# Thinning the semaphore waits in the attention half of the pipelined step on the Scalar, Tensor and Vector engines

A Trainium2 kernel in raw Bass, reviewed for correctness before it was run.

## The reference

~~~python
import numpy as np
import jax
import jax.numpy as jnp
def _softmax(x, axis=-1):
    return jax.nn.softmax(x, axis=axis)
def _gelu(x):
    return jax.nn.gelu(x, approximate=True)
def _silu(x):
    return jax.nn.silu(x)
def _sigmoid(x):
    return jax.nn.sigmoid(x)
def _layernorm(x, axis=-1, eps=1e-05):
    m = jnp.mean(x, axis=axis, keepdims=True)
    v = jnp.var(x, axis=axis, keepdims=True)
    return (x - m) / jnp.sqrt(v + eps)
def _scatter_add(tgt, idx, src, axis=0):
    return tgt.at[idx].add(src)
def _segment_sum(src, seg, n):
    return jax.ops.segment_sum(src, seg, n)
kernel_name = 'mk_metaformer_d1_conv_nchw512_r2_ff7dfa'
def setup_inputs(seed: int=0):
    np.random.seed(seed)
    _w = jnp.asarray
    def _rec_inputs():
        import jax
        import jax.numpy as jnp
        _gk = jax.random.key(seed)
        x = 7.22e-05 + 1 * jax.random.normal(jax.random.fold_in(_gk, 1), (4, 256, 32, 32), jnp.float32)
        return x
    x = _rec_inputs()
    def _L0_conv_setup():
        import jax, jax.numpy as jnp
        import numpy as np
        from jax import lax
        NUM_HEADS = 4
        NUM_GROUPS = 32
        EPS = 1e-05
        def group_norm(x, gamma, beta):
            b, c, t = x.shape
            xg = x.reshape(b, NUM_GROUPS, c // NUM_GROUPS, t)
            mu = jnp.mean(xg, axis=(2, 3), keepdims=True)
            var = jnp.var(xg, axis=(2, 3), keepdims=True)
            xg = (xg - mu) * lax.rsqrt(var + EPS)
            x = xg.reshape(b, c, t)
            return x * gamma[None, :, None] + beta[None, :, None]
        def conv1d_same(x, w, b):
            k = w.shape[-1]
            left = (k - 1) // 2
            right = k - 1 - left
            y = lax.conv_general_dilated(x, w, window_strides=(1,), padding=[(left, right)], dimension_numbers=('NCH', 'OIH', 'NCH'))
            return y + b[None, :, None]
        def qkv_attention(qkv):
            ch = qkv.shape[1] // 3
            q, k, v = jnp.split(qkv, 3, axis=1)
            scale = float(ch) ** (-0.25)
            w = jnp.einsum('bct,bcs->bts', q * scale, k * scale)
            w = jax.nn.softmax(w.astype(jnp.float32), axis=-1).astype(qkv.dtype)
            return jnp.einsum('bts,bcs->bct', w, v)
        key = jax.random.key(seed)
        ks = jax.random.split(key, 5)
        B, C, H, W = (4, 256, 32, 32)
        x = jax.random.normal(ks[0], (B, C, H, W), dtype=jnp.float32)
        gn_gamma = jnp.ones((C,), dtype=jnp.float32)
        gn_beta = jnp.zeros((C,), dtype=jnp.float32)
        qkv_w = jax.random.normal(ks[1], (3 * C, C, C // 16), dtype=jnp.float32) * 0.02
        qkv_b = jax.random.normal(ks[2], (3 * C,), dtype=jnp.float32) * 0.02
        proj_w = jax.random.normal(ks[3], (C, C, 5), dtype=jnp.float32) * 0.02
        proj_b = jax.random.normal(ks[4], (C,), dtype=jnp.float32) * 0.02
        return {'x': x, 'gn_gamma': gn_gamma, 'gn_beta': gn_beta, 'qkv_w': qkv_w, 'qkv_b': qkv_b, 'proj_w': proj_w, 'proj_b': proj_b}
    _L0_conv_all = _L0_conv_setup()
    _L0_conv_in = {k: v for k, v in _L0_conv_all.items() if k in ('gn_gamma', 'gn_beta', 'qkv_w', 'qkv_b', 'proj_w', 'proj_b')}
    del _L0_conv_all
    def _L0_ffn_setup():
        import jax, jax.numpy as jnp
        import numpy as np
        MARK_AX = 0
        OPCODE_BASE = 16
        OP_SHL = OPCODE_BASE + 23
        OP_SHR = OPCODE_BASE + 24
        ALU_LO = 32
        ALU_HI = 40
        AX_CARRY_LO = 48
        OUTPUT_LO = 64
        OUTPUT_HI = 72
        B, SEQ, D = (8, 16384, 256)
        key = jax.random.key(seed)
        ks = jax.random.split(key, 6)
        x = jax.random.uniform(ks[0], (B, SEQ, D), dtype=jnp.float32) * 0.4
        mark = (jax.random.uniform(ks[1], (B, SEQ)) < 0.75).astype(jnp.float32)
        op_sel = jax.random.randint(ks[2], (B, SEQ), 0, 3)
        lo = jax.random.randint(ks[3], (B, SEQ), 0, 16)
        hi = jax.random.randint(ks[4], (B, SEQ), 0, 16)
        sa = jax.random.randint(ks[5], (B, SEQ), 0, 16)
        oh = lambda idx: jax.nn.one_hot(idx, 16, dtype=jnp.float32)
        x = x.at[..., MARK_AX].set(mark)
        x = x.at[..., OP_SHL].set((op_sel == 1).astype(jnp.float32))
        x = x.at[..., OP_SHR].set((op_sel == 2).astype(jnp.float32))
        x = x.at[..., ALU_LO:ALU_LO + 16].set(oh(lo))
        x = x.at[..., ALU_HI:ALU_HI + 16].set(oh(hi))
        x = x.at[..., AX_CARRY_LO:AX_CARRY_LO + 16].set(oh(sa))
        return {'x_bd': x}
    _L0_ffn_all = _L0_ffn_setup()
    _L0_ffn_in = {k: v for k, v in _L0_ffn_all.items() if k in ()}
    del _L0_ffn_all
    return {'x': x, 'L0_conv_gn_gamma': _L0_conv_in['gn_gamma'], 'L0_conv_gn_beta': _L0_conv_in['gn_beta'], 'L0_conv_qkv_w': _L0_conv_in['qkv_w'], 'L0_conv_qkv_b': _L0_conv_in['qkv_b'], 'L0_conv_proj_w': _L0_conv_in['proj_w'], 'L0_conv_proj_b': _L0_conv_in['proj_b']}
def reference(x, L0_conv_gn_gamma, L0_conv_gn_beta, L0_conv_qkv_w, L0_conv_qkv_b, L0_conv_proj_w, L0_conv_proj_b):
    import jax
    import jax.numpy as jnp
    def _L0_conv_ref(x, gn_gamma, gn_beta, qkv_w, qkv_b, proj_w, proj_b):
        import jax, jax.numpy as jnp
        import numpy as np
        from jax import lax
        NUM_HEADS = 4
        NUM_GROUPS = 32
        EPS = 1e-05
        def group_norm(x, gamma, beta):
            b, c, t = x.shape
            xg = x.reshape(b, NUM_GROUPS, c // NUM_GROUPS, t)
            mu = jnp.mean(xg, axis=(2, 3), keepdims=True)
            var = jnp.var(xg, axis=(2, 3), keepdims=True)
            xg = (xg - mu) * lax.rsqrt(var + EPS)
            x = xg.reshape(b, c, t)
            return x * gamma[None, :, None] + beta[None, :, None]
        def conv1d_same(x, w, b):
            k = w.shape[-1]
            left = (k - 1) // 2
            right = k - 1 - left
            y = lax.conv_general_dilated(x, w, window_strides=(1,), padding=[(left, right)], dimension_numbers=('NCH', 'OIH', 'NCH'))
            return y + b[None, :, None]
        def qkv_attention(qkv):
            ch = qkv.shape[1] // 3
            q, k, v = jnp.split(qkv, 3, axis=1)
            scale = float(ch) ** (-0.25)
            w = jnp.einsum('bct,bcs->bts', q * scale, k * scale)
            w = jax.nn.softmax(w.astype(jnp.float32), axis=-1).astype(qkv.dtype)
            return jnp.einsum('bts,bcs->bct', w, v)
        b, c = (x.shape[0], x.shape[1])
        spatial = x.shape[2:]
        t = int(np.prod(spatial))
        xf = x.reshape(b, c, t)
        qkv = conv1d_same(group_norm(xf, gn_gamma, gn_beta), qkv_w, qkv_b)
        qkv = qkv.reshape(b * NUM_HEADS, -1, t)
        h = qkv_attention(qkv)
        h = h.reshape(b, -1, t)
        h = conv1d_same(h, proj_w, proj_b)
        return (xf + h).reshape(b, c, *spatial)
    def _L0_ffn_ref(x_bd):
        import jax, jax.numpy as jnp
        import numpy as np
        MARK_AX = 0
        OPCODE_BASE = 16
        OP_SHL = OPCODE_BASE + 23
        OP_SHR = OPCODE_BASE + 24
        ALU_LO = 32
        ALU_HI = 40
        AX_CARRY_LO = 48
        OUTPUT_LO = 64
        OUTPUT_HI = 72
        B, SEQ, D = (8, 16384, 256)
        hot = x_bd > 0.5
        first16 = lambda off: jnp.argmax(hot[..., off:off + 16], axis=-1).astype(jnp.int32)
        lo = first16(ALU_LO)
        hi = first16(ALU_HI)
        sa = first16(AX_CARRY_LO)
        val = lo + 16 * hi
        shl = jnp.left_shift(val, sa) & 255
        shr = jnp.right_shift(val, sa)
        mark = hot[..., MARK_AX]
        is_shl = hot[..., OP_SHL]
        is_shr = jnp.logical_and(hot[..., OP_SHR], jnp.logical_not(is_shl))
        act_shl = jnp.logical_and(mark, is_shl)
        act_shr = jnp.logical_and(mark, is_shr)
        active = jnp.logical_or(act_shl, act_shr)
        res = jnp.where(act_shl, shl, jnp.where(act_shr, shr, 0))
        res = jnp.clip(res, 0, 255)
        rlo = res & 15
        rhi = res >> 4
        amp = 2.0 * active.astype(x_bd.dtype)
        add_lo = amp[..., None] * jax.nn.one_hot(rlo, 16, dtype=x_bd.dtype)
        add_hi = amp[..., None] * jax.nn.one_hot(rhi, 16, dtype=x_bd.dtype)
        out = x_bd.at[..., OUTPUT_LO:OUTPUT_LO + 16].add(add_lo)
        out = out.at[..., OUTPUT_HI:OUTPUT_HI + 16].add(add_hi)
        return out
    def _gn(v, G=32, eps=1e-05):
        B_, C_, H_, W_ = v.shape
        g = v.reshape(B_, G, C_ // G, H_, W_)
        m = jnp.mean(g, axis=(2, 3, 4), keepdims=True)
        s = jnp.var(g, axis=(2, 3, 4), keepdims=True)
        return ((g - m) / jnp.sqrt(s + eps)).reshape(v.shape)
    def _ln_c(v, eps=1e-06):
        m = jnp.mean(v, axis=1, keepdims=True)
        s = jnp.var(v, axis=1, keepdims=True)
        return (v - m) / jnp.sqrt(s + eps)
    def _ln_t(v, eps=1e-05):
        m = jnp.mean(v, axis=-1, keepdims=True)
        s = jnp.var(v, axis=-1, keepdims=True)
        return (v - m) / jnp.sqrt(s + eps)
    def _to_tokens(v):
        B_, C_, H_, W_ = v.shape
        return v.reshape(B_, C_, H_ * W_).transpose(0, 2, 1)
    def _from_tokens(t, like):
        B_, C_, H_, W_ = like.shape
        return t.transpose(0, 2, 1).reshape(B_, C_, H_, W_)
    x = x + _L0_conv_ref(_ln_c(x), L0_conv_gn_gamma, L0_conv_gn_beta, L0_conv_qkv_w, L0_conv_qkv_b, L0_conv_proj_w, L0_conv_proj_b)
    t = _to_tokens(x)
    t = t + _L0_ffn_ref(_ln_t(t))
    x = _from_tokens(t, x)
    return x
_drawn_inputs = setup_inputs
def setup_inputs(seed=0):
    import zlib
    import numpy as np
    out = dict(_drawn_inputs(seed))
    spreads = {'L0_conv_gn_gamma': (1.0, 0.553), 'L0_conv_gn_beta': (0.0, 0.1)}
    factors = {'L0_conv_qkv_b': 6.799, 'L0_conv_proj_b': 5.306}
    for name, (base, spread) in spreads.items():
        noise = np.random.default_rng([zlib.crc32(name.encode()), seed]).standard_normal(out[name].shape)
        drawn = base * np.exp(spread * noise) if base else spread * noise
        out[name] = jnp.asarray(drawn.astype(out[name].dtype))
    for name, factor in factors.items():
        out[name] = (out[name] * factor).astype(out[name].dtype)
    return out
~~~

## The kernel before

This version passed the check below.

Parts that the change does not touch are left out, as marked.

~~~python
from contextlib import ExitStack
import concourse.bass as bass
from concourse import mybir
F32 = mybir.dt.float32
F16 = mybir.dt.float16
I32 = mybir.dt.int32
ALU = mybir.AluOpType
ACT = mybir.ActivationFunctionType
X = mybir.AxisListType.X
ABSMAX = bass.bass_isa.ReduceOp.absmax
P = 128
NB, T, C = 4, 1024, 256
CT = C // P
HALF = T // 2
TAPS, PTAPS = 16, 5
PH_TAPS = TAPS // 2
PAIRS, TILES = 2, 3
STEPS = PAIRS * NB
D = 64
UNITS = 16
SLOTS = 18
SEQW = HALF + PH_TAPS
HW = HALF + 2
LEFT = 4
EXP23 = float(1 << 23)
PROB_BITS = 13
WK, UK, QK, PK = 13, 13, 14, 14
def build(nc, x_tok, w_qkv, b_qkv, gamma, beta, w_proj, b_proj, ident_in, group_in, ramp_in, out_tok):
    with ExitStack() as ctx:
        def sb(name, shape, dt):
            return ctx.enter_context(nc.sbuf_tensor(name, shape, dt))
        def ps(name, shape):
            return ctx.enter_context(nc.psum_tensor(name, shape, F32))
        def sem(name):
            return ctx.enter_context(nc.semaphore(name))
        W = sb("W", [P, TILES, 2, CT, 3, PH_TAPS, P], F16)
        U = sb("U", [P, 2, CT, NB, 3, SEQW], F16)
# ... lines 38 to 49 left out
        H = [sb(f"H{p}", [P, 2, NB, 2, HW], F16) for p in range(PAIRS)]
# ... lines 51 to 77 left out
        PWN = PAIRS * PTAPS * C
# ... lines 79 to 98 left out
        names = """par_in pads x_in0 x_in1 z_done zT_done gstat_done gmm_done ab_done eo_done diff_done uhi_done
            ulo_done ln_sq ln_var gn_var gn_sq ws_in0 ws_in1 ws_used wam_done war_done wsc_done wsum_done wsum_used whi_done
            bam_done bar_done conv_done m_done y0_done y1_done yam_done yar_done ysc_done
            s_done nb_done e_done pn_done t_done ph_done pl_done pv_done ht_done hs_done hh_done hl_done
            vt_done vh_done vl_done qk_hi qk_done pw_in pwam_done pwar_done pwsc_done pwhi_done pw_done
            xf_in0 xf_in1 xf_used zf_done base_done pj_done pj_used f_var f_sq o_sum zz_done o_done out_sent0 out_sent1
            c_a c_b c_g c_w c_u c_y c_s c_h c_k c_f c_p c_z""".split()
        S = {n: sem(n) for n in names}
        class Chain:
            def __init__(self, eng, name, run, per_run):
                self.eng, self.sem, self.start, self.per_run, self.n = eng, S[name], run * per_run, per_run, 0
            def done(self, ins):
                ins.then_inc(self.sem, 1)
                self.n += 1
            def wait(self):
                self.eng.wait_ge(self.sem, self.start + self.n)
            def step(self, ins):
                self.done(ins)
                self.wait()
            def end(self):
                assert self.n == self.per_run, (self.sem, self.n, self.per_run)
# ... lines 120 to 140 left out
        def is_int(v):
            return isinstance(v, int)
        def wait(eng, name, value):
            if not (is_int(value) and value <= 0):
                eng.wait_ge(S[name], value)
# ... lines 146 to 192 left out
        def _(pool):
            g = nc.gpsimd
            def weights(m):
                pool.wait_ge(S["wam_done"], m + 1)
                g.partition_all_reduce(amr[:, 0:1], am[:, 0:1], P, ABSMAX).then_inc(S["war_done"], 1)
                for c in range(CT):
                    wait(pool, "wsum_used", 2 * m + c)
                    pool.wait_ge(S[f"ws_in{c}"], 16 * (m + 1))
                    g.tensor_tensor(wsum, wst[:, c, 0], wst[:, c, 1], ALU.add).then_inc(S["wsum_done"], 1)
            def group_norm(b):
                pool.wait_ge(S["eo_done"], 4 * (b + 1))
                wait(pool, "ulo_done", 3 * b)
                for d in range(2):
                    g.tensor_tensor(diff[:, d, :, 0:SEQW - 1], eo[:, :, 1, d:d + SEQW - 1], eo[:, :, 0, 1:SEQW],
# ... lines 207 to 232 left out
            step(0, False, True)
            with pool.Fori(1, NB) as n:
                step(n, True, False)
            for m in range(3, 6):
                weights(m)
            pool.wait_ge(S["wsum_used"], 12)
            for p in range(PAIRS):
                for e in (0, HW - 1):
                    g.memset(H[p][:, :, :, :, e:e + 1].rearrange("p a b r w -> p (a b r) w"), 0.0).then_inc(S["pads"], 1)
            step(NB, True, False)
            with pool.Fori(NB + 1, STEPS) as n:
                step(n, True, False)
            amax(3 * STEPS - 1)
            pool.wait_ge(S["pwam_done"], 1)
            g.partition_all_reduce(amr[:, 3:4], am[:, 3:4], P, ABSMAX).then_inc(S["pwar_done"], 1)
            pool.wait_ge(S["pw_in"], 32)
            def out_sum(b):
                pool.wait_ge(S["zz_done"], 8 * (b + 1))
                if b >= 2:
                    pool.wait_ge(S[f"out_sent{b % 2}"], 16)
                g.tensor_tensor(ob[:, b % 2], x1, zz, ALU.add).then_inc(S["o_sum"], 1)
            for b in range(NB):
                pool.wait_ge(S["zf_done"], 8 * (b + 1))
                g.tensor_tensor(base[:, b % 2], base[:, b % 2], xf[:, b % 2], ALU.add).then_inc(S["c_z"], 1)
                pool.wait_ge(S["c_z"], b + 1)
                g.tensor_tensor(base[:, b % 2], base[:, b % 2], pbb[:, :].rearrange("p (o c) -> p o c", o=1)
                                .to_broadcast([P, 8, C]), ALU.add).then_inc(S["base_done"], 1)
                if b >= 1:
                    out_sum(b - 1)
            out_sum(NB - 1)
        @block.scalar
        def _(act):
            a = nc.scalar.activation
            def sqrt(asked, done, runs, width):
                act.wait_ge(S[asked], runs)
                a(nt[:, 1, 0:width], nt[:, 0, 0:width], ACT.Sqrt).then_inc(S[done], 1)
            def weights(m):
                j = m % 3
                act.wait_ge(S["wsc_done"], m + 1)
                if m >= 3:
                    act.wait_ge(S["conv_done"], 27 + 3 * j + 3)
                for c in range(CT):
                    a(W[:, j, 0, c, 1:3], wst[:, c], ACT.Copy, scale=wsc[:, 0, m:m + 1]).then_inc(S["whi_done"], 1)
                    act.wait_ge(S["wsum_done"], 2 * m + c + 1)
                    a(W[:, j, 0, c, 0], wsum, ACT.Copy, scale=wsc[:, 0, m:m + 1]).then_inc(S["whi_done"], 1)
            def group_norm(b):
                sqrt("gn_var", "gn_sq", b + 1, CT)
                act.wait_ge(S["ab_done"], b + 1)
                act.wait_ge(S["pads"], 2)
                wait(act, "ulo_done", 3 * b)
                for c, src in ((0, psS), (1, psT)):
                    for r in range(2):
                        a(eo[:, c, r, LEFT:LEFT + HALF], src[:, r * HALF:(r + 1) * HALF], ACT.Identity,
                          bias=ab[:, c, 1:2], scale=ab[:, c, 0:1]).then_inc(S["eo_done"], 1)
                act.wait_ge(S["eo_done"], 4 * (b + 1))
                a(U[:, 0, :, b, 0, 0:SEQW - 1], eo[:, :, 0, 1:SEQW], ACT.Copy).then_inc(S["uhi_done"], 1)
                for d in range(2):
                    act.wait_ge(S["diff_done"], 2 * b + d + 1)
                    a(U[:, 0, :, b, 1 + d, 0:SEQW - 1], diff[:, d, :, 0:SEQW - 1], ACT.Copy) \
                        .then_inc(S["uhi_done"], 1)
            def qk_hi(run, hd):
                act.wait_ge(S["ysc_done"], run + 1)
                a(stack[0:D, hd, 0, :], yqk[0:D, :], ACT.Copy, scale=ysc[0:D, 0:1]).then_inc(S["qk_hi"], 1)
                a(stack[D:P, hd, 1, :], yqk[D:P, :], ACT.Copy, scale=ysc[D:P, 0:1]).then_inc(S["qk_hi"], 1)
            def step(n, p, b, attn, conv, extra):
                k = n - 1
                for i in range(SLOTS):
                    if extra and i in EX0:
                        kind, e = EX0[i]
                        if kind == "ln":
                            sqrt("ln_var", "ln_sq", e + 1, 8)
                        if kind == "w":
                            weights(e)
                        if kind == "gn":
                            group_norm(e)
                    if attn and i == 0:
                        act.wait_ge(S["vt_done"], k + 1)
                        act.wait_ge(S["ysc_done"], 3 * k + 1)
                        vt = psT[:, :].rearrange("p (s h c) -> p s h c", s=8, h=2)
                        a(vT[:, :, 0, 0:D], vt[:, :, 0, :], ACT.Copy, scale=vscale[:, 0:1]).then_inc(S["vh_done"], 1)
                        a(vT[:, :, 1, D:P], vt[:, :, 1, :], ACT.Copy, scale=vscale[:, 0:1]).then_inc(S["vh_done"], 1)
                    if attn and 1 <= i <= UNITS:
                        u = i - 1
                        act.wait_ge(S["t_done"], 16 * k + u + 1)
                        wait(act, "pv_done", 4 * k + u // 4)
                        a(probT[:, 0, :, u % 4 * P:(u % 4 + 1) * P], psT[:, :].rearrange("p (s t) -> p s t", s=8),
                          ACT.Copy).then_inc(S["ph_done"], 1)
                    if attn and i < UNITS:
                        u, hd = i, i // 8
                        act.wait_ge(S["nb_done"], 16 * k + u + 1)
                        wait(act, "t_done", 16 * k + u)
                        a(prob, psS[:, :], ACT.Exp, bias=smx[:, 1:2], scale=esc[:, hd, 0:1],
                          accum_out=smx[:, 2:3]).then_inc(S["e_done"], 1)
                    if conv and i in (2, 8, 14):
                        j = i // 6
                        act.wait_ge(S["conv_done"], 9 * n + 3 * j + 1)
                        wait(act, "y1_done", 3 * n + j)
                        a(m_sb[:, :], bank[0][:, :], ACT.Identity, bias=qb[:, 3 * p + j:3 * p + j + 1],
                          scale=isc[:, 3 * p + j:3 * p + j + 1]).then_inc(S["m_done"], 1)
                    if attn and i == 1:
                        qk_hi(3 * k + 2, 1)
                    if conv and i == 13:
                        qk_hi(3 * n + 1, 0)
                    if attn and i in (5, 9, 13, 17):
                        gi = (i - 5) // 4
                        hd, r = gi // 2, gi % 2
                        R, O = D * hd, D * (1 - hd)
                        act.wait_ge(S["pv_done"], 4 * k + gi + 1)
                        a(hbuf[R:R + D, 0, :], psV[O:O + D, :], ACT.Copy, scale=2.0 ** -PROB_BITS) \
                            .then_inc(S["ht_done"], 1)
                        act.wait_ge(S["hs_done"], 4 * k + gi + 1)
                        a(H[pa(n, p)][R:R + D, 0, ba(n, b), r, 1:1 + HALF], hbuf[R:R + D, 1, :], ACT.Copy) \
                            .then_inc(S["hh_done"], 1)
            sqrt("ln_var", "ln_sq", 1, 8)
            weights(0)
            group_norm(0)
            step(0, 0, 0, False, True, True)
            with act.Fori(1, NB) as n:
                step(n, 0, n, True, True, False)
            for m in range(3, 6):
                weights(m)
            step(NB, 1, 0, True, True, False)
            with act.Fori(NB + 1, STEPS) as n:
                step(n, 1, n - NB, True, True, False)
            step(STEPS, 2, 0, True, False, False)
            act.wait_ge(S["pwsc_done"], 1)
            a(pw[:, 0].rearrange("p a k o -> p (a k o)"), pws, ACT.Copy, scale=pwsc[:, 0:1]).then_inc(S["pwhi_done"], 1)
            for b in range(NB):
                sqrt("f_var", "f_sq", b + 1, 8)
        @block.tensor
        def _(pe):
            mm, tr = nc.tensor.matmul, nc.tensor.transpose
            batch_reg = pe.alloc_register("batch")
            def fresh(b):
                if is_int(b):
                    return b
                pe.reg_mov(batch_reg, b)
                return pe.snap(batch_reg)
            def z_transpose(b):
                pe.wait_ge(S["z_done"], 8 * (b + 1))
                wait(pe, "eo_done", 4 * b)
                for i in range(8):
                    j, r = i // 2, i % 2
                    for c, dst in ((0, psS), (1, psT)):
                        last = tr(dst[:, r * HALF + j * P:r * HALF + (j + 1) * P], xs[:, b % 2, i, c * P:(c + 1) * P],
                                  ident[:, :])
                last.then_inc(S["zT_done"], 1)
            def group_mean(b):
                pe.wait_ge(S["gstat_done"], b + 1)
                mm(psV[:, 0:2 * CT], group[:, :], gs[:, :, 0:2].rearrange("p c k -> p k c"), start=True, stop=True) \
                    .then_inc(S["gmm_done"], 1)
            def step(n, p, b, attn, conv, extra):
                k = n - 1
                for i in range(SLOTS):
                    if extra and i in PE0:
                        (z_transpose if PE0[i][0] == "zT" else group_mean)(PE0[i][1])
                    if attn and i in (5, 9, 13, 17):
                        gi = (i - 5) // 4
                        hd = gi // 2
                        pe.wait_ge(S["pl_done"], 16 * k + 4 * gi + 4)
                        if gi == 0:
                            pe.wait_ge(S["vl_done"], 2 * k + 2)
                        wait(pe, "hs_done", 4 * k + gi)
                        for s in range(8):
                            for l in range(2):
                                last = mm(psV[:, :], vT[:, s, hd, :], probT[:, l, s, :], start=(s + l == 0),
                                          stop=(s + l == 8))
                        last.then_inc(S["pv_done"], 1)
                    if attn and 1 <= i <= UNITS:
                        u = i - 1
                        pe.wait_ge(S["pn_done"], 16 * k + u + 1)
                        if u == 0:
                            pe.wait_ge(S["vl_done"], 2 * k + 2)
                        else:
                            pe.wait_ge(S["pl_done"], 16 * k + u)
                        for s in range(8):
                            last = tr(psT[:, s * P:(s + 1) * P], prob[:, s * P:(s + 1) * P], ident[:, :])
                        last.then_inc(S["t_done"], 1)
                    if attn and i < UNITS:
                        u, hd = i, i // 8
                        if u % 8 == 0:
                            pe.wait_ge(S["qk_done"], 2 * k + hd + 1)
                        wait(pe, "e_done", 16 * k + u)
                        for h in range(2):
                            for l in range(2):
                                last = mm(psS[:, h * HALF:(h + 1) * HALF], stack[:, hd, 0, u % 8 * P:(u % 8 + 1) * P],
                                          stack[:, hd, 1 + l, h * HALF:(h + 1) * HALF], start=(l == 0), stop=(l == 1))
                        last.then_inc(S["s_done"], 1)
                    if conv:
                        q = i // 2
                        j, kind = q // 3, q % 3
                        if i % 2 == 0:
                            wait(pe, ("m_done", "y0_done", "y1_done")[kind], 3 * n + j)
                            if kind == 0:
                                pe.wait_ge(S["wsum_used"], 2 * (3 * p + j + 1))
                            if i == 0:
                                pe.wait_ge(S["ulo_done"], 3 if extra else 3 * NB)
                        c = i % 2
                        bb = fresh(b)
                        for t in range(PH_TAPS):
                            for wl, ul in ((0, 0), (0, 1), (1, 0)):
                                last = mm(bank[kind][:, :], W[:, j, wl, c, kind, t, :], U[:, ul, c, bb, kind, t:t + HALF],
                                          start=(c == 0 and t == 0 and wl + ul == 0),
                                          stop=(c == 1 and t == PH_TAPS - 1 and wl == 1))
                        if i % 2 == 1:
                            last.then_inc(S["conv_done"], 1)
                if conv:
                    pe.wait_ge(S["y1_done"], 3 * n + 1)
                    if attn:
                        pe.wait_ge(S["pl_done"], 16 * n)
                    else:
                        pe.wait_ge(S["eo_done"], 4 * NB)
                    for s in range(8):
                        last = tr(psT[:, s * P:(s + 1) * P], yv[:, s * P:(s + 1) * P], ident[:, :])
                    last.then_inc(S["vt_done"], 1)
            pe.wait_ge(S["par_in"], 96)
            z_transpose(0)
            group_mean(0)
            step(0, 0, 0, False, True, True)
            with pe.Fori(1, NB) as n:
                step(n, 0, n, True, True, False)
            step(NB, 1, 0, True, True, False)
            with pe.Fori(NB + 1, STEPS) as n:
                step(n, 1, n - NB, True, True, False)
            step(STEPS, 2, 0, True, False, False)
            pe.wait_ge(S["hl_done"], 4 * STEPS)
            pe.wait_ge(S["pw_done"], 1)
            pe.wait_ge(S["pads"], 6)
            def project(b):
                for i in range(8):
                    j, r = i // 2, i % 2
                    bb = fresh(b)
                    wait(pe, "pj_used", b * 8)
                    for p in range(PAIRS):
                        for t in range(PTAPS):
                            d = r + t - 2
                            col = 1 + d // 2 + j * P
                            for hl, wl in ((0, 0), (0, 1), (1, 0)):
                                last = mm(pj[i][:, p * C:(p + 1) * C], H[p][:, hl, bb, d % 2, col:col + P],
                                          pw[:, wl, p, t, :], start=(t == 0 and hl + wl == 0),
                                          stop=(t == PTAPS - 1 and hl == 1), skip_group_check=True)
                    last.then_inc(S["pj_done"], 1)
            project(0)
            with pe.Fori(1, NB) as b:
                project(b)
        @block.vector
        def _(dve):
            v = nc.vector
            def layer_norm_stats(ch, src, dst):
                for i in range(8):
                    ch.done(v.bn_stats(st[:, i, :], src[:, i, :]))
                ch.wait()
                for i in range(8):
                    ch.done(v.bn_aggr(dst[:, i, :], st[:, i, :]))
                ch.wait()
            def layer_norm(b):
                ch = Chain(dve, "c_a", b, 21)
                dve.wait_ge(S[f"x_in{b % 2}"], 16 * (b // 2 + 1))
                layer_norm_stats(ch, xs[:, b % 2], ln[:, b])
                rstd(ch, dve, ln[:, b, :, 1], 1e-6, ln[:, b, :, 1], "ln_var", "ln_sq", b + 1)
                ch.end()
                for i in range(8):
                    v.tensor_scalar(xs[:, b % 2, i, :], xs[:, b % 2, i, :], ln[:, b, i, 0:1], ln[:, b, i, 1:2],
                                    ALU.subtract, ALU.mult).then_inc(S["z_done"], 1)
            def group_norm(b):
                ch = Chain(dve, "c_g", b, 19)
                dve.wait_ge(S["zT_done"], b + 1)
                for c, src in ((0, psS), (1, psT)):
                    for r in range(2):
                        ch.done(v.bn_stats(st[:, 2 * c + r, :], src[:, r * HALF:(r + 1) * HALF]))
                ch.wait()
                for c in range(CT):
                    ch.done(v.bn_aggr(gs[:, c, 0:2], st[:, 2 * c:2 * c + 2, :].rearrange("p a b -> p (a b)")))
                ch.wait()
                ch.step(v.tensor_tensor(gs[:, :, 2], gs[:, :, 0], gs[:, :, 0], ALU.mult))
                v.tensor_tensor(gs[:, :, 1], gs[:, :, 1], gs[:, :, 2], ALU.add).then_inc(S["gstat_done"], 1)
# ... lines 509 to 516 left out
                ch.step(v.tensor_tensor(gn[:, :, 2], par[:, 1, :], gn[:, :, 2], ALU.subtract))
                wait(dve, "eo_done", 4 * b)
                ch.done(v.tensor_scalar(ab[:, :, 0], gn[:, :, 1], usc[:, 0:1], None, ALU.mult))
                v.tensor_scalar(ab[:, :, 1], gn[:, :, 2], usc[:, 0:1], None, ALU.mult).then_inc(S["ab_done"], 1)
# ... lines 521 to 528 left out
            def weights(m):
                j = m % 3
                ch = Chain(dve, "c_w", m, 6)
                for c in range(CT):
                    dve.wait_ge(S[f"ws_in{c}"], 16 * (m + 1))
                    ch.done(v.tensor_reduce(am[:, 4 + c:5 + c], wst[:, c].rearrange("p s k o -> p (s k o)"), X, ALU.max,
                                            apply_absolute_value=True))
                ch.wait()
                v.tensor_tensor(am[:, 0:1], am[:, 4:5], am[:, 5:6], ALU.max).then_inc(S["wam_done"], 1)
                dve.wait_ge(S["war_done"], m + 1)
# ... lines 539 to 563 left out
                    ch.step(v.tensor_scalar(esc[:, j - 1, 0:1], ysc[:, 1:2], ysc[:, 1:2], D ** -0.5, ALU.mult, ALU.mult))
                    v.tensor_scalar(esc[:, j - 1, 1:2], esc[:, j - 1, 0:1], -1.0, None, ALU.mult) \
                        .then_inc(S["ysc_done"], 1)
                ch.end()
            def finish_y(n, p, j):
                y = yv if j == 0 else yqk
                dve.wait_ge(S["conv_done"], 9 * n + 3 * j + 3)
                dve.wait_ge(S["m_done"], 3 * n + j + 1)
                v.scalar_tensor_tensor(y[:, HALF:T], bank[2][:, :], isc[:, 3 * p + j:3 * p + j + 1], m_sb[:, :], ALU.mult,
                                       ALU.add).then_inc(S["y1_done"], 1)
                dve.wait_ge(S["y1_done"], 3 * n + j + 1)
                dve.wait_ge(S["y0_done"], 3 * n + j + 1)
                v.tensor_reduce(am[:, 2:3], y[:, :], X, ALU.max, apply_absolute_value=True).then_inc(S["yam_done"], 1)
            def qk_lo(run, hd, runs):
                ch = Chain(dve, "c_k", runs, 3)
                dve.wait_ge(S["qk_hi"], 2 * runs + 2)
                ch.done(v.scalar_tensor_tensor(stack[D:P, hd, 0, :], yqk[0:D, :], ysc[0:D, 0:1], stack[0:D, hd, 0, :],
                                               ALU.mult, ALU.subtract))
                ch.step(v.scalar_tensor_tensor(stack[D:P, hd, 2, :], yqk[D:P, :], ysc[D:P, 0:1], stack[D:P, hd, 1, :],
                                               ALU.mult, ALU.subtract))
                ch.step(v.tensor_copy(stack[0:D, hd, 1, :], stack[D:P, hd, 1, :]))
                v.tensor_copy(stack[0:D, hd, 2, :], stack[D:P, hd, 2, :]).then_inc(S["qk_done"], 1)
                ch.end()
            def step(n, p, b, attn, conv, extra):
                k = n - 1
                for i in range(SLOTS):
                    if extra and i in EX0:
                        kind, e = EX0[i]
                        {"ln": layer_norm, "w": weights, "gn": group_norm}[kind](e)
                    if attn and i == 0:
                        vt = psT[:, :].rearrange("p (s h c) -> p s h c", s=8, h=2)
                        dve.wait_ge(S["vh_done"], 2 * k + 2)
                        for hd in range(2):
                            v.scalar_tensor_tensor(vT[:, :, hd, D * (1 - hd):D * (2 - hd)], vt[:, :, hd, :], vscale[:, 0:1],
                                                   vT[:, :, hd, D * hd:D * (hd + 1)], ALU.mult, ALU.subtract) \
                                .then_inc(S["vl_done"], 1)
                    if attn and 1 <= i <= UNITS:
                        u = i - 1
                        dve.wait_ge(S["ph_done"], 16 * k + u + 1)
                        v.tensor_tensor(probT[:, 1, :, u % 4 * P:(u % 4 + 1) * P],
                                        psT[:, :].rearrange("p (s t) -> p s t", s=8),
                                        probT[:, 0, :, u % 4 * P:(u % 4 + 1) * P], ALU.subtract) \
                            .then_inc(S["pl_done"], 1)
                    if attn and i < UNITS:
                        u, hd = i, i // 8
                        ch = Chain(dve, "c_s", 16 * k + u, 2)
                        dve.wait_ge(S["s_done"], 16 * k + u + 1)
                        ch.step(v.reduce_max(smx[:, 0:1], psS[:, :], X))
                        v.tensor_scalar(smx[:, 1:2], smx[:, 0:1], esc[:, hd, 1:2], None, ALU.mult) \
                            .then_inc(S["nb_done"], 1)
                        dve.wait_ge(S["e_done"], 16 * k + u + 1)
                        ch.step(v.reciprocal(smx[:, 3:4], smx[:, 2:3]))
                        v.tensor_scalar(prob, prob, smx[:, 3:4], 2.0 ** PROB_BITS, ALU.mult, ALU.mult) \
                            .then_inc(S["pn_done"], 1)
                        ch.end()
                    if attn and i == 0:
                        finish_y(k, pa(n, p), 2)
                    if attn and i == 1:
                        scale_y(3 * k + 2, 2, k)
                    if attn and i == 2:
                        qk_lo(3 * k + 2, 1, 2 * k + 1)
                    if conv and i in (4, 10, 16):
                        j = i // 6
                        dve.wait_ge(S["conv_done"], 9 * n + 3 * j + 2)
                        dve.wait_ge(S["m_done"], 3 * n + j + 1)
                        if j == 0:
                            wait(dve, "vt_done", n)
                        else:
                            wait(dve, "qk_hi", 4 * n + 2 * (j - 1))
                        y = yv if j == 0 else yqk
                        v.scalar_tensor_tensor(y[:, 0:HALF], bank[1][:, :], isc[:, 3 * p + j:3 * p + j + 1], m_sb[:, :],
                                               ALU.mult, ALU.add).then_inc(S["y0_done"], 1)
                    if conv and i in (6, 12):
                        finish_y(n, p, i // 6 - 1)
                    if conv and i in (7, 13):
                        scale_y(3 * n + i // 6 - 1, i // 6 - 1, n)
                    if conv and i == 14:
                        qk_lo(3 * n + 1, 0, 2 * n)
                    if attn and i in (5, 9, 13, 17):
                        gi = (i - 5) // 4
                        hd, r = gi // 2, gi % 2
                        R = D * hd
                        Hb = H[pa(n, p)]
                        dve.wait_ge(S["ht_done"], 4 * k + gi + 1)
                        wait(dve, "hh_done", 4 * k + gi)
                        v.scalar_tensor_tensor(hbuf[R:R + D, 1, :], psV[R:R + D, :], 2.0 ** -PROB_BITS,
                                               hbuf[R:R + D, 0, :], ALU.mult, ALU.add).then_inc(S["hs_done"], 1)
                        dve.wait_ge(S["hh_done"], 4 * k + gi + 1)
                        v.tensor_tensor(Hb[R:R + D, 1, ba(n, b), r, 1:1 + HALF], hbuf[R:R + D, 1, :],
                                        Hb[R:R + D, 0, ba(n, b), r, 1:1 + HALF], ALU.subtract).then_inc(S["hl_done"], 1)
            dve.wait_ge(S["par_in"], 96)
            ch = Chain(dve, "c_b", 0, 6)
            ch.done(v.tensor_reduce(am[:, 4:5], par[:, 0, :], X, ALU.max, apply_absolute_value=True))
            ch.step(v.tensor_reduce(am[:, 5:6], par[:, 1, :], X, ALU.max, apply_absolute_value=True))
            v.tensor_scalar(am[:, 1:2], am[:, 4:5], (8.0 * T) ** 0.5, am[:, 5:6], ALU.mult, ALU.add) \
                .then_inc(S["bam_done"], 1)
            dve.wait_ge(S["bar_done"], 1)
            pow2(ch, amr[:, 1:2], UK, usc[:, 0:1], usc[:, 1:2])
            ch.end()
            layer_norm(0)
            weights(0)
            group_norm(0)
            step(0, 0, 0, False, True, True)
            with dve.Fori(1, NB) as n:
                step(n, 0, n, True, True, False)
            for m in range(3, 6):
                weights(m)
            step(NB, 1, 0, True, True, False)
            with dve.Fori(NB + 1, STEPS) as n:
                step(n, 1, n - NB, True, True, False)
            step(STEPS, 2, 0, True, False, False)
            ch = Chain(dve, "c_p", 0, 4)
            dve.wait_ge(S["pw_in"], 32)
            v.tensor_reduce(am[:, 3:4], pws, X, ALU.max, apply_absolute_value=True).then_inc(S["pwam_done"], 1)
            dve.wait_ge(S["pwar_done"], 1)
            pow2(ch, amr[:, 3:4], PK, pwsc[:, 0:1], pwsc[:, 1:2])
            v.tensor_scalar(alpha[:, :], vsc[:, :], pwsc[:, 1:2], None, ALU.mult).then_inc(S["pwsc_done"], 1)
            ch.end()
            dve.wait_ge(S["pwhi_done"], 1)
            v.scalar_tensor_tensor(pw[:, 1].rearrange("p a k o -> p (a k o)"), pws, pwsc[:, 0:1],
                                   pw[:, 0].rearrange("p a k o -> p (a k o)"), ALU.mult, ALU.subtract) \
                .then_inc(S["pw_done"], 1)
            def base_z(b):
                dve.wait_ge(S[f"xf_in{b % 2}"], 16 * (b // 2 + 1))
                for i in range(8):
                    v.tensor_scalar(base[:, b % 2, i, :], xf[:, b % 2, i, :], ln[:, b, i, 0:1], ln[:, b, i, 1:2],
                                    ALU.subtract, ALU.mult).then_inc(S["zf_done"], 1)
            LF = 61
            base_z(0)
            for b in range(NB):
                if b + 1 < NB:
                    base_z(b + 1)
                ch = Chain(dve, "c_f", b, LF)
                dve.wait_ge(S["base_done"], b + 1)
                if b >= 1:
                    dve.wait_ge(S["o_sum"], b)
                for i in range(8):
                    dve.wait_ge(S["pj_done"], 8 * b + i + 1)
                    ch.step(v.scalar_tensor_tensor(x1[:, i, :], pj[i][:, 0:C], alpha[:, b:b + 1], base[:, b % 2, i, :],
                                                   ALU.mult, ALU.add))
                    v.scalar_tensor_tensor(x1[:, i, :], pj[i][:, C:2 * C], alpha[:, NB + b:NB + b + 1], x1[:, i, :],
                                           ALU.mult, ALU.add).then_inc(S["pj_used"], 1)
                dve.wait_ge(S["pj_used"], 8 * (b + 1))
                stats = ln[:, b]
                layer_norm_stats(ch, x1, stats)
                rstd(ch, dve, stats[:, :, 1], 1e-5, stats[:, :, 1], "f_var", "f_sq", b + 1)
                for i in range(8):
                    v.tensor_scalar(zz[:, i, :], x1[:, i, :], stats[:, i, 0:1], stats[:, i, 1:2], ALU.subtract,
                                    ALU.mult).then_inc(S["zz_done"], 1)
                dve.wait_ge(S["zz_done"], 8 * (b + 1))
                score = tail[:, 0:3, :]
                for w, off in enumerate((32, 40, 48)):
                    ch.step(v.scalar_tensor_tensor(hot, zz[:, :, off:off + 16], 0.5,
                                                   ramp[:, 0:1, :].to_broadcast([P, 8, 16]), ALU.is_gt, ALU.mult))
                    ch.step(v.tensor_reduce(tail[:, w, :], hot, X, ALU.max))
                ch.step(v.tensor_scalar(tail[:, 3:6, :], score, -1.0, 16.0, ALU.mult, ALU.add))
                ch.step(v.scalar_tensor_tensor(tail[:, 3:6, :], score, 0.5, tail[:, 3:6, :], ALU.is_gt, ALU.mult))
                lo, hi, sa = tail[:, 3, :], tail[:, 4, :], tail[:, 5, :]
                ch.done(v.scalar_tensor_tensor(taili[:, 0, :], hi, 16.0, lo, ALU.mult, ALU.add))
                ch.step(v.tensor_copy(taili[:, 1, :], sa))
                ch.done(v.tensor_tensor(taili[:, 2, :], taili[:, 0, :], taili[:, 1, :], ALU.logical_shift_left))
                ch.step(v.tensor_tensor(taili[:, 3, :], taili[:, 0, :], taili[:, 1, :], ALU.logical_shift_right))
                ch.step(v.tensor_scalar(taili[:, 2, :], taili[:, 2, :], 255, None, ALU.bitwise_and))
                mark, shl, shr, a1, a2 = (tail[:, 6 + q, :] for q in range(5))
                for q, ch_ in ((mark, 0), (shl, 39), (shr, 40)):
                    ch.done(v.tensor_scalar(q, zz[:, :, ch_], 0.5, None, ALU.is_gt))
                ch.wait()
                ch.step(v.tensor_tensor(a1, mark, shl, ALU.mult))
                ch.step(v.tensor_tensor(mark, mark, a1, ALU.subtract))
# ... lines 733 to 754 left out
def kernel(x, L0_conv_gn_gamma, L0_conv_gn_beta, L0_conv_qkv_w, L0_conv_qkv_b, L0_conv_proj_w, L0_conv_proj_b):
# ... lines 756 to 768 left out
    ramp = np.tile(np.concatenate([16 - np.arange(16), np.arange(16)]).astype(np.float32), (P, 1))
# ... lines 770 to 781 left out
    for name, a in data.items():
        arrays[name] = np.ascontiguousarray(a)
        args.append(nc.dram_tensor(name, a.shape, mybir.dt.from_np(a.dtype), kind="ExternalInput").ap())
    args.append(nc.dram_tensor("out_tok", (NB, T, C), F32, kind="ExternalOutput").ap())
# ... lines 786 to 790 left out
~~~

## The change

The change removes waits from the attention pipeline where an engine's earlier waits should already establish the same ordering. At the first unit or first group of a step, the Scalar and Tensor engines no longer wait for the previous step's totals on `pv_done`, `t_done`, `hs_done` and `e_done`. The Vector engine drops its `hh_done` wait ahead of the `hbuf` write. Arithmetic, buffers and increments stay as they were, and the aim is fewer sequencer instructions per unrolled step.

~~~diff
--- before.py
+++ after.py
@@ -313,15 +313,17 @@
                         a(vT[:, :, 1, D:P], vt[:, :, 1, :], ACT.Copy, scale=vscale[:, 0:1]).then_inc(S["vh_done"], 1)
                     if attn and 1 <= i <= UNITS:
                         u = i - 1
                         act.wait_ge(S["t_done"], 16 * k + u + 1)
-                        wait(act, "pv_done", 4 * k + u // 4)
+                        if u >= 4:
+                            act.wait_ge(S["pv_done"], 4 * k + u // 4)
                         a(probT[:, 0, :, u % 4 * P:(u % 4 + 1) * P], psT[:, :].rearrange("p (s t) -> p s t", s=8),
                           ACT.Copy).then_inc(S["ph_done"], 1)
                     if attn and i < UNITS:
                         u, hd = i, i // 8
                         act.wait_ge(S["nb_done"], 16 * k + u + 1)
-                        wait(act, "t_done", 16 * k + u)
+                        if u:
+                            act.wait_ge(S["t_done"], 16 * k + u)
                         a(prob, psS[:, :], ACT.Exp, bias=smx[:, 1:2], scale=esc[:, hd, 0:1],
                           accum_out=smx[:, 2:3]).then_inc(S["e_done"], 1)
                     if conv and i in (2, 8, 14):
                         j = i // 6
@@ -391,9 +393,10 @@
                         hd = gi // 2
                         pe.wait_ge(S["pl_done"], 16 * k + 4 * gi + 4)
                         if gi == 0:
                             pe.wait_ge(S["vl_done"], 2 * k + 2)
-                        wait(pe, "hs_done", 4 * k + gi)
+                        if gi:
+                            pe.wait_ge(S["hs_done"], 4 * k + gi)
                         for s in range(8):
                             for l in range(2):
                                 last = mm(psV[:, :], vT[:, s, hd, :], probT[:, l, s, :], start=(s + l == 0),
                                           stop=(s + l == 8))
@@ -411,9 +414,10 @@
                     if attn and i < UNITS:
                         u, hd = i, i // 8
                         if u % 8 == 0:
                             pe.wait_ge(S["qk_done"], 2 * k + hd + 1)
-                        wait(pe, "e_done", 16 * k + u)
+                        if u:
+                            pe.wait_ge(S["e_done"], 16 * k + u)
                         for h in range(2):
                             for l in range(2):
                                 last = mm(psS[:, h * HALF:(h + 1) * HALF], stack[:, hd, 0, u % 8 * P:(u % 8 + 1) * P],
                                           stack[:, hd, 1 + l, h * HALF:(h + 1) * HALF], start=(l == 0), stop=(l == 1))
@@ -644,9 +648,8 @@
                         hd, r = gi // 2, gi % 2
                         R = D * hd
                         Hb = H[pa(n, p)]
                         dve.wait_ge(S["ht_done"], 4 * k + gi + 1)
-                        wait(dve, "hh_done", 4 * k + gi)
                         v.scalar_tensor_tensor(hbuf[R:R + D, 1, :], psV[R:R + D, :], 2.0 ** -PROB_BITS,
                                                hbuf[R:R + D, 0, :], ALU.mult, ALU.add).then_inc(S["hs_done"], 1)
                         dve.wait_ge(S["hh_done"], 4 * k + gi + 1)
                         v.tensor_tensor(Hb[R:R + D, 1, ba(n, b), r, 1:1 + HALF], hbuf[R:R + D, 1, :],
~~~

## The check

The check is the build for the chip, then a run in the instruction-level simulator with its race detector on. The run must end, and the outputs must be finite and agree with the reference within bounds. The ways it can end:

A. it passes
B. a data race: two accesses to the same memory (SBUF, PSUM or DRAM) that nothing orders, a PSUM bank conflict among them
C. a semaphore race: a wait that different increments can meet, or an increment or clear that is not ordered with a wait and can change what the wait sees
D. deadlock or hang: instructions wait on each other for ever, whether the build finds the cycle, the simulator stops, or the run times out
E. NaN or inf turns up in an output or on the way
F. wrong values: finite, but they differ from the reference by more than the check allows
G. a read of memory that was never written or still holds another tile's data, or an access out of bounds
H. the build refuses the kernel: no space, an operand or instruction that the hardware rules do not allow, or a check of the builder such as low-precision accumulation
I. the chip stops the program with an error

## The review, before the run

Only waits are removed; no increment, operand or address changes. Each removed wait therefore needs another line giving the same ordering. `k` runs 0 to 7 without a gap: `Fori(1, NB)`, `step(NB)`, `Fori(NB + 1, STEPS)`, `step(STEPS)`. At `k = 0` the removed first-unit thresholds are 0, so they never ordered anything there, including against the earlier use of `psS`, `psT` and `psV` by group norm.

**`psV`, PE, `hs_done >= 4k` at gi = 0 (least trusted).** PE overwrites `psV`. The earlier readers are ACT's copy into `hbuf[.., 0]` and DVE's `scalar_tensor_tensor` for gi = 3 of step k-1.
- PE still waits `pl_done >= 16k + 4`, which DVE reaches at slot 4 of step k.
- At slot 17 of step k-1, DVE waited `hh_done >= 4(k-1)+3+1 = 4k`. ACT raises `hh_done` only after `act.wait_ge(S["hs_done"], 4 * k + gi + 1)`, which is also 4k there.
- So the path is psV read, `hs_done`, ACT, `hh_done`, DVE, `pl_done`, PE. It does not depend on DVE instructions completing in program order.
- ACT's own `psV` read is covered because DVE waits `ht_done` before its read.
- For gi = 1 to 3 the direct wait stays.

**`psS`, PE, `e_done >= 16k` at u = 0.** The score matmul overwrites what `reduce_max` and Exp of unit 15 in step k-1 read.
- At slot 16 of that step PE waited `pn_done >= 16(k-1)+15+1 = 16k`.
- DVE raises `pn_done` after `dve.wait_ge(S["e_done"], 16 * k + u + 1)`, and after `ch.step` on `reduce_max`.
- Both readers are finished, so no PE write can meet an ACT or DVE read in those banks.

**`prob`, ACT, `t_done >= 16k` at u = 0.** Exp overwrites `prob`, which PE's transposes read. At slot 16 of step k-1 ACT itself waited `t_done >= 16(k-1)+16 = 16k` before the probability copy. This is the same engine, semaphore and value.

**`probT`, ACT, `pv_done >= 4k` for u = 0..3.** At slot 17 of step k-1 ACT waited `pv_done >= 4(k-1)+4 = 4k` before copying `psV`. `SLOTS = 18`, so slot 17 exists. The retained branch starts at u = 4, where the threshold first exceeds 4k, and it waits for 4k+1, 4k+2 and 4k+3 as before. DVE's write of the low half follows `ph_done`, so it inherits this order.

**`hbuf[.., 1]`, DVE, `hh_done >= 4k + gi`.** The next write must follow ACT's read for the previous group.
- DVE's retained `dve.wait_ge(S["hh_done"], 4 * k + gi + 1)`, placed before the `hl_done` subtraction, gave exactly this value one group earlier.
- For gi = 0 it comes from gi = 3 of the previous step.
- DVE's own read of `hbuf` in that subtraction was never ordered by this wait: the value was already observed before the subtraction issued. That same-engine pair is unchanged.

**Semaphores.** Each affected semaphore is incremented by one engine: `pv_done` and `t_done` by PE, `hs_done` by DVE, `e_done` and `hh_done` by ACT. Totals stay at 32 or 128 over eight steps. No clear is added in the code shown. The Python conditions test `u` and `gi`, which are build-time integers even when `k` is a loop value.

**Deadlock.** Removing waits adds no dependency, and every remaining threshold was already reachable.

**Vector quadrant hazard.** As the Trainium skill's VectorE page describes, it needs an instruction with two SBUF tensor inputs starting in different quadrants. The subtraction reads `hbuf[R:R+D]` and `Hb[R:R+D]`, both from R. The write of `hbuf` takes one PSUM and one SBUF tensor. The `ht_done` wait also remains between them.

**Numerics and memory.** No values, shapes, dtypes or accumulation flags change. No read moves ahead of its producer: `nb_done`, `s_done`, `t_done`, `ph_done`, `pl_done`, `vl_done` and `qk_done` waits all remain.

**Left-out lines.** Buffer aliasing could hide there. On ACT and DVE the dropped waits repeat values already observed by the same engine, and on PE the transitive paths carry the same ordering, so aliasing gains no new exposure.

A 95%, B 3%, C 0.5%, D 0.5%, E 0.2%, F 0.4%, G 0.2%, H 0.1%, I 0.1%.

Forecast: A

## The result

The version passed the check.

## Which parts matter

Each of these was run through the same check:

- the change without its part at lines 317 to 317 (from `wait(act, "pv_done", 4 * k + u // 4)`) of the kernel before: passed the check
- the change without its part at lines 323 to 323 (from `wait(act, "t_done", 16 * k + u)`) of the kernel before: passed the check
- the change without its part at lines 395 to 395 (from `wait(pe, "hs_done", 4 * k + gi)`) of the kernel before: passed the check

## Why

The change only removes waits, and each removed value had already been observed, directly or through a chain, before the access it guarded. The full version passed, so all five removals together satisfy the check. `k` runs 0 to 7 without a gap, so "the previous step" always means `k - 1`. At `k = 0` the removed first-unit thresholds are 0 and ordered nothing.

**`psV` on PE, gi = 0.** PE overwrites what ACT and DVE read for gi = 3 of step `k - 1`. DVE's read raises `hs_done` to 4k. ACT raises `hh_done` to 4k only after `act.wait_ge(S["hs_done"], 4 * k + gi + 1)`. At slot 17 DVE waits `dve.wait_ge(S["hh_done"], 4 * k + gi + 1)`, which is 4k there. Only later, at slot 4 of step `k`, does it raise `pl_done` to 16k + 4, which PE awaits. ACT's own read is covered because DVE waits `ht_done` first. Three waits carry DVE's read through this chain: ACT's `hs_done` wait, DVE's retained `hh_done` wait and PE's `pl_done` wait. A second route exists: ACT raises `vh_done` for step `k` after the same `hs_done` wait, DVE raises `vl_done` after waiting `vh_done`, and PE waits `vl_done` at gi = 0. The change also deletes an `hh_done` wait on DVE. Deleting the retained one instead would cut the first chain, though not the second route, and would leave the `hl_done` subtraction reading `Hb` without waiting for ACT's write.

**`hbuf` on DVE.** The dropped `wait(dve, "hh_done", 4 * k + gi)` repeats the value that DVE's retained wait reached one group earlier: gi - 1, or gi = 3 of the previous step.

**`psS` on PE, u = 0.** At slot 16 of the previous step PE waits `pn_done` up to 16k. DVE raises that only after waiting `e_done` to 16k and after `ch.step` on `reduce_max`. Both readers of `psS` have therefore finished.

**`prob` on ACT, u = 0.** At slot 16 of the previous step ACT itself waits `t_done` up to 16(k-1) + 16 = 16k, on the same semaphore.

**`probT` on ACT, u = 0 to 3.** At slot 17 ACT waits `pv_done` up to 4(k-1) + 4 = 4k. At u = 4 the threshold becomes 4k + 1, and ACT has not observed it yet: in slot 5 the probability copy comes before the gi = 0 `psV` copy that waits for it. The guard `if u >= 4:` therefore starts at the right unit. With `u > 4`, ACT would overwrite `probT` columns that the gi = 0 products read with no `pv_done` wait. Only PE's program order ahead of `t_done` would then stand between the two. Whether the detector accepts that is not run.

The removals in the first unit or group are not the only redundant waits. By the same chains the retained `hs_done` waits for gi = 1 to 3, the `e_done` waits for u >= 1 and ACT's `t_done` waits for u >= 1 look implied too. Removing them is not run.

Three runs each kept one original wait (`pv_done`, `t_done`, `hs_done`) and applied the rest; all passed. The full version shows that those waits are not needed for a pass, and these runs show that each does no harm when kept. They do not test the chains by cutting a link. No run puts back the `e_done` or the `hh_done` wait, and no removal was run by itself. No run above drops a wait that the argument calls necessary.

## On a chip

The orderings rest on completion semaphores in the code, so nothing shown suggests that they weaken on silicon, but no chip run is shown. The Trainium skill's PSUM page says that a PE write meeting a Vector or Scalar access in one bank and quadrant raises an error instead of stalling, so the `psS` and `psV` chains would matter there just as much. DVE's own read of `hbuf` before its next write of the same rows has no completion wait of its own in the lines shown, before or after the change; the `ch.step` waits that DVE passes in the units between the two cover it.

## The review in hindsight

The forecast was right. The deciding step was the `psV` chain: "the path is psV read, `hs_done`, ACT, `hh_done`, DVE, `pl_done`, PE". It follows the order through a third engine to the exact value 4k and does not assume that DVE instructions complete in program order. It also checks the wait that survives, which matters because the change deletes another `hh_done` wait nearby.

The other four removals were each closed by a value: 16k on `pn_done` and on `t_done`, 4k on `pv_done` from slot 17, and the retained `hh_done` wait one group earlier. The review also noticed that `u = 4` is "where the threshold first exceeds 4k", which is the boundary that makes the new condition sound.

No real flaw shows. It could have added that ACT's slot 5 reaches the u = 4 copy before its own `pv_done` wait for that group, which makes the boundary more than a repeat of an observed value.

## What to carry to other kernels

When a change removes waits, write down the value each one demanded and find where the same engine last waited for that value, or a chain of increments that implies it. Do this across the loop boundary as well as inside one trip. In a chain, check that the waits it passes through are not themselves among the lines removed. For a wait kept under a condition, find the first unit at which its threshold exceeds what the engine has already observed, directly or through a chain; the condition must include that unit.
